# A change to a kernel

A Trainium2 kernel in Tile for eight cores. Each change is traced through the code before it is run; then its result is given, and at the end why.

## The inputs

From the reference program:

~~~python
kernel_name = 'mk_prb_d1_jaxref_r8_febe3a'
~~~

The reference program's inputs, by name, type and shape, before any split over the cores:

~~~text
L0_attn_x: bfloat16 [1, 1024, 256]
L0_attn_wq: bfloat16 [256, 256]
L0_attn_wk: bfloat16 [256, 256]
L0_attn_wv: bfloat16 [256, 256]
L0_attn_wo: bfloat16 [256, 256]
L0_ffn_gate_weight: bfloat16 [64, 256]
L0_ffn_w_gate: bfloat16 [64, 256, 96]
L0_ffn_w_up: bfloat16 [64, 256, 96]
L0_ffn_w_down: bfloat16 [64, 96, 256]
~~~

## The kernel

This version passes the check below.

~~~python
import numpy as np
import ml_dtypes
import concourse.bass as bass
from concourse import mybir
BF = mybir.dt.bfloat16
F32 = mybir.dt.float32
ACT = mybir.ActivationFunctionType
ALU = mybir.AluOpType
AX = mybir.AxisListType
PE = mybir.EngineType.PE
CORES = ("core_a", "core_b", "hbm")
GROUP = [list(range(8))]
def input_shard_spec():
    return {
        "L0_attn_x": (None, CORES, None),
        "L0_attn_wq": (CORES, None),
        "L0_attn_wk": (CORES, None),
        "L0_attn_wv": (CORES, None),
        "L0_attn_wo": (None, CORES),
        "L0_ffn_w_gate": (CORES, None, None),
        "L0_ffn_w_up": (CORES, None, None),
        "L0_ffn_w_down": (CORES, None, None),
    }
def _tables():
    ident = np.eye(128, dtype=np.float32)
    proj = np.zeros((128, 160), np.float32)
    for r in range(32):
        h, d = divmod(r, 16)
        swap, sign = r ^ 1, -1.0 if r % 2 == 0 else 1.0
        proj[32 + r, 32 * h + d] = 0.5
        proj[32 + swap, 32 * h + 16 + d] = 0.5 * sign
        proj[r, 64 + r] = 0.5
        proj[swap, 96 + r] = 0.5 * sign
        proj[64 + r, 128 + r] = 1.0
    selq = np.zeros((128, 128), np.float32)
    for c in range(128):
        row = 64 + c // 32 % 2 * 16 + c % 16
        selq[row, c] = 1.0
        selq[32 + row, c] = 1.0
    consts = np.concatenate([ident, proj, selq], axis=1)
    pos = np.arange(1024, dtype=np.float32)[:, None]
    inv = (10000.0 ** (-(np.arange(0, 16, 2, dtype=np.float32) / 16))).astype(np.float32)
    ang = (pos * inv).astype(np.float32)
    sin = np.repeat(np.sin(ang), 2, axis=1).T
    cos = np.repeat(np.cos(ang), 2, axis=1).T
    cs = np.concatenate([cos, sin] * 2 + [cos] * 2 + [sin] * 2, axis=0)
    return consts.astype(ml_dtypes.bfloat16), cs.astype(ml_dtypes.bfloat16)
SAFE = int(np.float32(np.exp(60.0)).view(np.int32))
ENGS = [mybir.EngineType.PE, mybir.EngineType.Activation, mybir.EngineType.DVE]
MORE = [mybir.EngineType.Pool, mybir.EngineType.SP]
def kernel(tc, ins, outs):
    nc = tc.nc
    with tc.manual_schedule():
        _kernel(tc, nc, ins, outs[0])
def _kernel(tc, nc, ins, out):
    x = ins["L0_attn_x"]
    gate = ins["L0_ffn_gate_weight"]
    consts_np, cs_np = _tables()
    consts_d = nc.inline_tensor(consts_np, name="consts_tab")
    cs_d = nc.inline_tensor(cs_np, name="rope_tab")
    wown = nc.dram_tensor("wown", [8, 8, 128], BF)
    with (
        tc.sbuf_pool(name="const", bufs=1) as cp,
        tc.sbuf_pool(name="work", bufs=1) as wp,
        tc.sbuf_pool(name="exps", bufs=4) as ep,
        tc.sbuf_pool(name="ffn", bufs=3) as fp,
        tc.psum_pool(name="po", bufs=1) as pop,
        tc.psum_pool(name="sc", bufs=4) as scp,
        tc.psum_pool(name="gu", bufs=3) as gup,
    ):
        def sc_tile(shape, dt=F32):
            return scp.tile(shape, dt, name="sc")
        def gu_tile(shape, dt=F32):
            return gup.tile(shape, dt, name="gu")
        xo = cp.tile([128, 256], BF, name="xo")
        cst = cp.tile([128, 416], BF, name="cst")
        cs = cp.tile([128, 1024], BF, name="cs")
        wqkv = cp.tile([96, 256], BF, name="wqkv")
        gw = cp.tile([64, 256], BF, name="gw")
        wo4 = cp.tile([128, 2, 4, 32], BF, name="wo4")
        wg = [cp.tile([128, 4, 2, 96], BF, name=f"wg{g}") for g in range(2)]
        wu = [cp.tile([128, 4, 2, 96], BF, name=f"wu{g}") for g in range(2)]
        wd = cp.tile([128, 2, 3, 256], BF, name="wd")
        wgp = cp.tile([128, 2, 2, 3, 4, 32], BF, name="wgp")
        wup = cp.tile([128, 2, 2, 3, 4, 32], BF, name="wup")
        va = cp.tile([128, 8, 2, 17], BF, name="va")
        eps = cp.tile([128, 1], F32, name="eps")
        warm = cp.tile([128, 512], BF, name="warm")
        xnA = cp.tile([128, 2, 8, 128], BF, name="xnA")
        xs = cp.tile([128, 8, 256], BF, name="xs")
        pieces = ((0, 2), (2, 2), (4, 2), (6, 1), (7, 1))
        recvs = [cp.tile([128, 9, 32 * n], BF, name=f"recv{t}") for t, n in pieces]
        fins = [cp.tile([128, 8, 32 * n], BF, name=f"fin{t}") for t, n in pieces]
        bigs = cp.tile([128, 8, 2], BF, name="bigs")
        pieces += ((0, 8),)
        again = len(pieces) - 1
        recvs.append(cp.tile([128, 9, 256], BF, name="recv_again"))
        fins.append(cp.tile([128, 8, 256], BF, name="fin_again"))
        shared = [xnA[:, 0, :, :], xnA[:, 1, :, :], xs[:], wown[:, :, :]] + [bigs[:]] + [t[:, 0:8, :] for t in recvs + fins]
        coll = tc.collective(replica_groups=GROUP, shared_outs=shared, sems=3 + len(pieces))
        def load_expert(eng, dst, name, g):
            eng.dma_start(out=dst[g][:],
                          in_=ins[name][4 * g:4 * g + 4, :, :].rearrange("e (p k) i -> p e k i", k=2))
        nc.sync.dma_start(out=xo[:], in_=x[0, :, :])
        nc.vector.memset(eps[:], 1e-5)
        tiny = wp.tile([128, 1], F32, name="tiny")
        nc.scalar.activation(out=tiny[:], in_=eps[:], func=ACT.Abs_reciprocal_sqrt)
        nc.scalar.dma_start(out=cst[:], in_=consts_d[:, :])
        load_expert(nc.sync, wg, "L0_ffn_w_gate", 0)
        nc.gpsimd.dma_start(out=gw[:], in_=gate[:, :])
        nc.scalar.dma_start(out=wqkv[32:64, :], in_=ins["L0_attn_wk"][:, :])
        nc.sync.dma_start(out=wqkv[0:32, :], in_=ins["L0_attn_wq"][:, :])
        nc.scalar.dma_start(out=wqkv[64:96, :], in_=ins["L0_attn_wv"][:, :])
        nc.sync.dma_start(out=cs[:], in_=cs_d[:, :])
        ident = cst[:, 0:128]
        projm = cst[0:96, 128:288]
        selq = cst[:, 288:416]
        nc.vector.memset(warm[:], 0.0)
        pid = nc.gpsimd.partition_id()
        nc.gpsimd.memset(va[:, :, :, 16], 1.0)
        later = cp.tile([128, 128], F32, name="later")
        cc = coll.__enter__()
        sems = list(cc.sems)
        used = {}
        def push(dst, src, tag, after=None, **how):
            sem = used[after] if after is not None else sems.pop(0)
            used[tag] = sem
            inc = cc.remote_dma_broadcast_einops(dst, src, remote_sem=sem, **how)
            cc.wait_inc(sem, inc, acquire=[dst])
        wps = pop.tile([128, 512], F32, name="po")
        def keep_warm(n, cols=512):
            for _ in range(n):
                nc.tensor.matmul(wps[:, 0:cols], lhsT=warm[:, 0:128],
                                 rhs=warm[:, 0:cols], start=True, stop=True)
        keep_warm(6)
        keep_warm(3, 128)
        st = wp.tile([128, 6], F32, name="st")
        mv = wp.tile([128, 2], F32, name="mv")
        rs = wp.tile([128, 1], F32, name="rs")
        nc.vector.bn_stats(out=st[:], in_=xo[:])
        nc.vector.bn_aggr(out=mv[:], in_=st[:])
        r0 = wp.tile([128, 1], F32, name="r0")
        nc.scalar.activation(out=r0[:], in_=mv[:, 1:2], func=ACT.Abs_reciprocal_sqrt, bias=eps[:, 0:1])
        nc.scalar.activation(out=tiny[:], in_=eps[:], func=ACT.Exp)
        xof = wp.tile([128, 256], F32, name="xof")
        xohl = wp.tile([128, 2, 256], BF, name="xohl")
        nc.vector.tensor_scalar(out=xohl[:, 0, :], in0=xo[:], scalar1=mv[:, 0:1], scalar2=r0[:, 0:1],
                                op0=ALU.subtract, op1=ALU.mult)
        nv = wp.tile([128, 2], F32, name="nv")
        nc.vector.tensor_scalar(out=nv[:, 0:1], in0=mv[:, 1:2], scalar1=1e-5, scalar2=-0.5, op0=ALU.add, op1=ALU.mult)
        nc.vector.tensor_scalar(out=nv[:, 1:2], in0=r0[:], scalar1=r0[:, 0:1], scalar2=nv[:, 0:1], op0=ALU.mult, op1=ALU.mult)
        xoT = wp.tile([128, 2, 2, 128], BF, name="xoT")
        for k in range(2):
            px = sc_tile([128, 128], BF)
            nc.tensor.transpose(px[:], xohl[:, 0, k::2], ident)
            nc.vector.tensor_copy(out=xoT[:, 0, k, :], in_=px[:])
        nc.vector.tensor_scalar(out=rs[:], in0=nv[:, 1:2], scalar1=1.5, scalar2=r0[:, 0:1], op0=ALU.add, op1=ALU.mult)
        nc.vector.tensor_scalar(out=xof[:], in0=xo[:], scalar1=mv[:, 0:1], scalar2=rs[:, 0:1],
                                op0=ALU.subtract, op1=ALU.mult)
        nc.vector.tensor_tensor(out=xohl[:, 1, :], in0=xof[:], in1=xohl[:, 0, :], op=ALU.subtract)
        for k in range(2):
            push(xnA[:, k, :, :], xoT[:, 0, k, :], f"xn{k}", repeat="R p t -> S p R t")
        nc.gpsimd.memset(wu[0][0:1, 0, 0, 0:1], 0.0)
        load_expert(nc.sync, wu, "L0_ffn_w_up", 0)
        load_expert(nc.sync, wg, "L0_ffn_w_gate", 1)
        load_expert(nc.sync, wu, "L0_ffn_w_up", 1)
        for a in range(2):
            nc.sync.dma_start(out=wo4[:, a, :, :],
                              in_=ins["L0_attn_wo"][128 * a:128 * a + 128, :].unsqueeze(1).broadcast_to([128, 4, 32]))
        for j in range(3):
            nc.sync.dma_start(
                out=wd[:, :, j, :],
                in_=ins["L0_ffn_w_down"][:, :, :].rearrange("(g e) (i j) h -> (e i) g j h", g=2, j=3)[:, :, j, :])
        def relayout(g):
            for src, dst in ((wg, wgp), (wu, wup)):
                if dst is wup and g == 0:
                    nc.gpsimd.memset(later[:], 0.0)
                    nc.gpsimd.affine_select(out=later[:], in_=later[:], pattern=[[-1, 128]], compare_op=ALU.is_ge,
                                            fill=-1e38, base=0, channel_multiplier=1)
                for k in range(2):
                    nc.gpsimd.tensor_copy(
                        out=dst[:, g, k, :, :, :],
                        in_=src[g][:, :, k, :].rearrange("p e (i j) -> p j e i", j=3))
        relayout(0)
        gwT = cp.tile([128, 2, 64], BF, name="gwT")
        pg = sc_tile([128, 2, 64], BF)
        for k in range(2):
            nc.tensor.transpose(pg[:, k, :], gw[:, k::2], ident[0:64, 0:64])
        nc.scalar.copy(out=gwT[:], in_=pg[:])
        wprj = cp.tile([128, 2, 160], BF, name="wprj")
        pw = sc_tile([128, 2, 160])
        for k in range(2):
            nc.tensor.matmul(pw[:, k, :], lhsT=wqkv[:, k::2], rhs=projm, start=(k == 0), stop=True,
                             skip_group_check=True)
        nc.scalar.copy(out=wprj[:], in_=pw[:])
        keep_warm(1)
        qT = cp.tile([128, 1024], BF, name="qT")
        kodd = cp.tile([128, 4, 128], BF, name="kodd")
        bqk = cp.tile([128, 1024], BF, name="bqk")
        def xn_of(k, hf):
            return xnA[:, k, 4 * hf:4 * hf + 4, :].rearrange("p a b -> p (a b)")
        def qk_raw(hf):
            lo = 512 * hf
            pq = sc_tile([128, 512])
            def mm(k):
                nc.tensor.matmul(pq[:], lhsT=wprj[:, k, 0:128], rhs=xn_of(k, hf), start=(k == 0), stop=(k == 1))
            return mm, lambda: nc.vector.tensor_tensor(out=bqk[:, lo:lo + 512], in0=pq[:], in1=cs[:, lo:lo + 512],
                                                       op=ALU.mult)
        px = sc_tile([128, 2, 128], BF)
        for k in range(2):
            nc.tensor.transpose(px[:, k, :], xohl[:, 1, k::2], ident)
        nc.scalar.copy(out=xoT[:, 1, :, :], in_=px[:])
        pl = sc_tile([128, 64])
        def logits(a):
            for k in range(2):
                nc.tensor.matmul(pl[:], lhsT=xoT[:, a, k, :], rhs=gwT[:, k, :], start=(a + k == 0), stop=(a + k == 2))
        logits(0)
        (mm0, raw0), (mm1, raw1) = qk_raw(0), qk_raw(1)
        mm0(0)
        mm1(0)
        logits(1)
        lg = wp.tile([128, 64], F32, name="lg")
        nc.vector.tensor_copy(out=lg[:], in_=pl[:])
        m8 = wp.tile([128, 8], F32, name="m8")
        nc.vector.max(out=m8[:], in_=lg[:])
        rest = wp.tile([128, 64], F32, name="rest")
        negm = wp.tile([128, 1], F32, name="negm")
        nc.vector.tensor_scalar(out=negm[:], in0=m8[:, 0:1], scalar1=-1.0, scalar2=None, op0=ALU.mult)
        nc.vector.match_replace(out=rest[:], in_to_replace=m8[:], in_values=lg[:], imm_value=-3e38)
        ea = wp.tile([128, 64], F32, name="ea")
        er = wp.tile([128, 64], F32, name="er")
        nc.scalar.activation(out=ea[:], in_=lg[:], func=ACT.Exp, bias=negm[:, 0:1])
        nc.scalar.activation(out=er[:], in_=rest[:], func=ACT.Exp, bias=negm[:, 0:1])
        wB = cp.tile([128, 2, 1024], BF, name="wB")
        def router_weights():
            es = wp.tile([128, 64], F32, name="es")
            den = wp.tile([128, 1], F32, name="den")
            nc.vector.tensor_tensor(out=es[:], in0=ea[:], in1=er[:], op=ALU.subtract)
            yield
            nc.vector.tensor_reduce(out=den[:], in_=es[:], axis=AX.X, op=ALU.add)
            yield
            rden = wp.tile([128, 1], F32, name="rden")
            nc.vector.reciprocal(out=rden[:], in_=den[:])
            yield
            wt = wp.tile([128, 64], BF, name="wt")
            nc.vector.tensor_scalar(out=wt[:], in0=es[:], scalar1=rden[:, 0:1], scalar2=0.5, op0=ALU.mult, op1=ALU.mult)
            yield wt
        def router_send(wt):
            pt = pop.tile([64, 128], BF, name="po")
            nc.tensor.transpose(pt[:], wt[:], ident)
            wT = cp.tile([64, 128], BF, name="wT")
            nc.vector.tensor_copy(out=wT[:], in_=pt[:])
            return wT
        def router_push(wT):
            push(wown[:, :, :], wT[:], "w", rearrange="R (S e) p -> S e R p")
            wf = wown[:, :, :].rearrange("e r p -> e (r p)")
            for g in range(2):
                for hf in range(2):
                    half = slice(512 * hf, 512 * hf + 512)
                    nc.sync.dma_start(out=wB[:, g, half],
                                      in_=wf[4 * g:4 * g + 4, half].unsqueeze(1).broadcast_to([4, 32, 512]))
        woT = cp.tile([128, 2, 128], BF, name="woT")
        def prepare_wo():
            pwo = sc_tile([128, 2, 128], BF)
            for a in range(2):
                nc.tensor.transpose(pwo[:, a, :], wo4[:, a, :, :].rearrange("p g f -> p (g f)"), ident)
            nc.scalar.copy(out=woT[:], in_=pwo[:])
        pos = []
        def values_proj(hf):
            if hf == 0:
                pos.append(pop.tile([128, 8, 32], F32, name="po"))
            pv = pos[0]
            for t in range(4 * hf, 4 * hf + 4):
                for k in range(2):
                    nc.tensor.matmul(pv[:, t, :], lhsT=xnA[:, k, t, :],
                                     rhs=wprj[:, k, 128:160], start=(t == 0 and k == 0), stop=(k == 1),
                                     skip_group_check=True)
        def values_copy():
            nc.scalar.copy(out=va[:, :, :, 0:16], in_=pos.pop()[:].rearrange("p t (h d) -> p t h d", h=2))
        def rope(hf):
            lo = 512 * hf
            pq = sc_tile([128, 512])
            nc.tensor.matmul(pq[:], lhsT=selq, rhs=bqk[:, lo:lo + 512], start=True, stop=True)
            return lambda: nc.scalar.copy(out=qT[:, lo:lo + 512], in_=pq[:])
        def copy_odd(hf, eng):
            mine = bqk[0:64, 512 * hf:512 * hf + 512].rearrange("p (a b t) -> p a b t", a=2, b=2)
            eng.tensor_copy(out=kodd[64:128, 2 * hf:2 * hf + 2, :], in_=mine[:, :, 1, :])
        def k_of(j, h):
            return kodd[64 + 32 * h:96 + 32 * h, j // 2, :] if j % 2 else bqk[32 * h:32 * h + 32, 128 * j:128 * j + 128]
        def scores(hf, js):
            q0 = 512 * hf
            units = []
            for j in js:
                qa = max(q0, 128 * j)
                sc = [sc_tile([128, 512]) for _ in range(2)]
                for h in range(2):
                    r0 = 32 * (h + 2 * (j % 2))
                    nc.tensor.matmul(sc[h][:, 0:q0 + 512 - qa], lhsT=k_of(j, h),
                                     rhs=qT[r0:r0 + 32, qa:q0 + 512], start=True, stop=True)
                units.append((hf, j, ep.tile([128, 2, 512], BF, name="ex", bufs=6), qa, sc))
            return units
        def exponents(hf, j, ex, qa, sc, between=lambda: None):
            w = 512 * hf + 512 - qa
            for h in range(2):
                nc.scalar.activation(out=ex[:, h, 0:w], in_=sc[h][:, 0:w], func=ACT.Exp)
                if h == 0:
                    between()
            if j >= 4 * hf:
                nc.gpsimd.affine_select(out=ex[:, :, 0:128], in_=ex[:, :, 0:128], pattern=[[0, 2], [1, 128]],
                                        compare_op=ALU.is_ge, fill=0.0, base=0, channel_multiplier=-1)
        ext = wp.tile([128, 2, 2, 4, 2], F32, name="ext")
        def spread_rows():
            big = wp.tile([128, 2], BF, name="big")
            nc.vector.tensor_reduce(out=big[:], in_=ext[:].rearrange("p s f t h -> p s (f t h)"), axis=AX.X, op=ALU.max)
            return big
        def spread_cores():
            most = wp.tile([128, 1], BF, name="most")
            nc.vector.tensor_reduce(out=most[:], in_=bigs[:].rearrange("p r f -> p (r f)"), axis=AX.X, op=ALU.max)
            return most
        def spread(most):
            pb = gu_tile([128, 128])
            nc.tensor.matmul(pb[:], lhsT=most[:].broadcast_to([128, 128]), rhs=ident, start=True, stop=True)
            top = wp.tile([1, 1], F32, name="top")
            nc.vector.tensor_reduce(out=top[:], in_=pb[0:1, :], axis=AX.X, op=ALU.max)
            return top
        def attended_with_max(hf):
            for i in range(4):
                t = 4 * hf + i
                n = 128 * (t + 1)
                for h in range(2):
                    sf = wp.tile([128, 1024], F32, name="sf")
                    for c in range(0, n, 512):
                        w = min(512, n - c)
                        ps = gu_tile([128, 512])
                        nc.tensor.matmul(ps[:, 0:w], lhsT=qT[32 * h:32 * h + 32, 128 * t:128 * t + 128],
                                         rhs=bqk[32 * h:32 * h + 32, c:c + w], start=True, stop=True)
                        nc.vector.tensor_copy(out=sf[:, c:c + w], in_=ps[:, 0:w])
                    nc.vector.tensor_tensor(out=sf[:, n - 128:n], in0=sf[:, n - 128:n], in1=later[:], op=ALU.add)
                    mx = wp.tile([128, 1], F32, name="mx")
                    nc.vector.tensor_reduce(out=mx[:], in_=sf[:, 0:n], axis=AX.X, op=ALU.max)
                    nc.vector.tensor_scalar(out=mx[:], in0=mx[:], scalar1=-1.0, scalar2=None, op0=ALU.mult)
                    eb = wp.tile([128, 1024], BF, name="eb")
                    nc.scalar.activation(out=eb[:, 0:n], in_=sf[:, 0:n], func=ACT.Exp, bias=mx[:, 0:1])
                    pt = gu_tile([128, 8, 128], BF)
                    for j in range(t + 1):
                        nc.tensor.transpose(pt[:, j, :], eb[:, 128 * j:128 * j + 128], ident)
                    et = wp.tile([128, 8, 128], BF, name="et")
                    nc.vector.tensor_copy(out=et[:, 0:t + 1, :], in_=pt[:, 0:t + 1, :])
                    pv = pop.tile([128, 17], F32, name="po")
                    for j in range(t + 1):
                        nc.tensor.matmul(pv[:], lhsT=et[:, j, :], rhs=va[:, j, h, :], start=(j == 0), stop=(j == t))
                    rm = wp.tile([128, 1], F32, name="rm")
                    nc.vector.reciprocal(out=rm[:], in_=pv[:, 16:17])
                    nc.vector.tensor_scalar(out=ats[hf][:, i, h, :], in0=pv[:, 0:16], scalar1=rm[:, 0:1],
                                            scalar2=None, op0=ALU.mult)
        def values(hf, j, ex, qa, sc):
            for i in range(4):
                if 4 * hf + i < j:
                    continue
                c0 = 512 * hf + 128 * i - qa
                for h in range(2):
                    nc.tensor.matmul(pos[0][:, hf, i, h, :], lhsT=ex[:, h, c0:c0 + 128], rhs=va[:, j, h, :],
                                     start=(hf == 0 and j == 0 and i == 0 and h == 0), stop=(j == 4 * hf + i),
                                     skip_group_check=True)
        def attended(hf, between=lambda: None):
            rd = ext[:, 0, hf, :, :]
            nc.vector.reciprocal(out=rd, in_=pos[0][:, hf, :, :, 16])
            nc.vector.tensor_copy(out=ext[:, 1, hf, :, :], in_=pos[0][:, hf, :, :, 16])
            between()
            at = wp.tile([128, 4, 2, 16], BF, name="at", bufs=2)
            nc.vector.tensor_tensor(out=at[:], in0=pos[0][:, hf, :, :, 0:16],
                                    in1=rd.unsqueeze(3).broadcast_to([128, 4, 2, 16]), op=ALU.mult)
            return at
        def wo_of(hf, i):
            rows = slice(32 * i, 32 * i + 32)
            return aTs[hf][rows, :], woT[rows, :, :].rearrange("f a j -> f (a j)")
        class Acc:
            def __init__(self, t, tiles):
                self.hf, self.i = divmod(t, 4)
                self.tiles = tiles
                self.left = [7] * len(tiles)
            def _add(self, lhsT, rhs, parts):
                for n in parts:
                    lo, hi = self.columns(n)
                    nc.tensor.matmul(self.tiles[n][:], lhsT=lhsT, rhs=rhs[:, lo:hi],
                                     start=self.left[n] == 7, stop=self.left[n] == 1)
                    self.left[n] -= 1
            def columns(self, n):
                ends = [0]
                for t in self.tiles:
                    ends.append(ends[-1] + t.shape[1])
                return ends[n:n + 2]
            def wo(self):
                self._add(*wo_of(self.hf, self.i), range(len(self.tiles)))
            def down(self, cs, halves=(0,)):
                for c in cs:
                    ch = chunks[6 * self.hf + c]
                    self._add(ch.hh[:, 128 * self.i:128 * self.i + 128], wd[:, ch.g, ch.j, :], halves)
        aTs = [wp.tile([128, 128], BF, name=f"aT{hf}") for hf in range(2)]
        def turned(hf, beside=None):
            if beside is None:
                pa = gu_tile([128, 128], BF)
                nc.tensor.transpose(pa[:], ats[hf][:].rearrange("p t h d -> p (t h d)"), ident)
                nc.scalar.copy(out=aTs[hf][:], in_=pa[:])
            else:
                nc.tensor.matmul(beside, lhsT=ats[hf][:].rearrange("p t h d -> p (t h d)"), rhs=ident, start=False,
                                 stop=True, skip_group_check=True)
                nc.vector.tensor_copy(out=aTs[hf][:], in_=beside)
        class Chunk:
            def __init__(self, hf, c, tiles):
                self.g, self.j = divmod(c, 3)
                self.hf, self.lo = hf, 512 * hf
                self.pg, self.pu = tiles
                self.hh = fp.tile([128, 512], BF, name="hh", bufs=12)
            def _mm(self, dst, w, ks=(0, 1)):
                for k in ks:
                    nc.tensor.matmul(dst, lhsT=w[:, self.g, k, self.j, :, :].rearrange("p e i -> p (e i)"),
                                     rhs=xn_of(k, self.hf), start=(k == 0), stop=(k == 1))
            def gate_part(self, k):
                if k == 0:
                    self.pg = self.pg()
                self._mm(self.pg, wgp, (k,))
            def tanh(self):
                self.sg = fp.tile([128, 512], BF, name="sg", bufs=4)
                nc.scalar.activation(out=self.sg[:], in_=self.pg, func=ACT.Tanh, scale=0.5)
            def gate(self):
                for k in range(2):
                    self.gate_part(k)
                self.tanh()
            def gated(self, a=0, b=512):
                if a == 0:
                    self.tg = fp.tile([128, 512], BF, name="tg", bufs=4)
                nc.vector.scalar_tensor_tensor(out=self.tg[:, a:b], in0=self.sg[:, a:b], scalar=1.0,
                                               in1=self.pg[:, a:b], op0=ALU.add, op1=ALU.mult)
            def up(self):
                self.pu = self.pu()
                self._mm(self.pu, wup)
            def product(self):
                self.sw = fp.tile([128, 512], BF, name="sw", bufs=7)
                nc.vector.tensor_tensor(out=self.sw[:], in0=self.tg[:], in1=self.pu, op=ALU.mult)
            def weigh(self, eng=None):
                (eng or nc.gpsimd).tensor_tensor(out=self.hh[:], in0=self.sw[:],
                                                 in1=wB[:, self.g, self.lo:self.lo + 512], op=ALU.mult)
            def weighed_up(self):
                self.sw = fp.tile([128, 512], BF, name="sw", bufs=7)
                nc.vector.tensor_tensor(out=self.sw[:], in0=wB[:, self.g, self.lo:self.lo + 512], in1=self.pu,
                                        op=ALU.mult)
            def late_product(self, a, b):
                nc.vector.tensor_tensor(out=self.hh[:, a:b], in0=self.tg[:, a:b], in1=self.sw[:, a:b], op=ALU.mult)
        def send_part(p, parts):
            push(recvs[p][:, 0:8, :], parts, f"part{p}", 'big' if p == again else None, rearrange="R p (S f) -> S p R f")
        def fold(p, eng):
            t0, n = pieces[p]
            f = 32 * n
            red = cp.tile([128, f], BF, name=f"red{p}")
            if eng is None:
                with nc.allow_low_precision(reason="summed in float32 and rounded once"):
                    nc.vector.tensor_reduce(out=red[:], in_=recvs[p][:].rearrange("p r f -> p f r"), axis=AX.X, op=ALU.add)
            else:
                pr = gu_tile([128, f])
                for r in (8, *range(8)):
                    nc.tensor.matmul(pr[:], lhsT=ident, rhs=recvs[p][:, r, :], start=(r == 8), stop=(r == 7))
                eng(out=red[:], in_=pr[:])
            return red
        def spread_out(p, red, eng):
            t0, n = pieces[p]
            push(fins[p][:], red[:], f"sum{p}", ("xn0", "part0", "w", "x", "part1", "part4")[p], repeat="R p f -> S p R f")
            eng.dma_start(
                out=out[0, 128 * t0:128 * (t0 + n), :].rearrange("(t p) d -> p t d", p=128),
                in_=fins[p][:].rearrange("p s f -> p (s f)").rearrange("p (t d) -> p t d", t=n))
        def gu_pair():
            return [lambda: gu_tile([128, 512])[:]] * 2
        chunks = [Chunk(n // 6, n % 6, gu_pair()) for n in range(12)]
        steps = [(0, 0)] + [st for c in range(11) for st in ((c + 1, 0), (c, 1))] + [(11, 1)]
        def step():
            c, s = steps.pop(0)
            if s == 0:
                chunks[c].gate()
                chunks[c].gated()
            else:
                chunks[c].up()
                chunks[c].product()
        for k in range(2):
            if k:
                mm0(k)
                mm1(k)
            for c in range(2):
                chunks[c].gate_part(k)
        router = router_weights()
        raw0()
        raw1()
        copy_odd(0, nc.vector)
        next(router)
        next(router)
        for c in range(2):
            chunks[c].tanh()
        ropes = []
        for hf in range(2):
            values_proj(hf)
            ropes.append(rope(hf))
        ropes[0]()
        next(router)
        ropes[1]()
        wt = next(router)
        values_copy()
        chunks[0].gated()
        chunks[0].up()
        quads = [(0, (0, 1)), (0, (2, 3))] + [(1, (j, j + 1)) for j in range(0, 8, 2)]
        first = scores(*quads[0])
        chunks[0].product()
        wT = router_send(wt)
        chunks[1].gated()
        relayout(1)
        router_push(wT)
        del steps[:3]
        ats = [None, None]
        before = []
        rows = []
        late = [lambda: rows.append(spread_rows())]
        weighed = iter(range(12))
        def attend():
            if not before:
                return
            if not pos:
                bank = pop.tile([128, 400], F32, name="po")
                pos.append(bank[:, 0:272].rearrange("p (f t h d) -> p f t h d", f=2, t=4, h=2))
                pos.append(bank[:, 272:400])
            unit = before.pop(0)
            values(*unit)
            hf, j = unit[:2]
            if j == 4 * hf + 3:
                ats[hf] = attended(hf, *(late if hf else ()))
        per_quad = [2, 4, 3, 3, 4, 3]
        for n, (hf, js) in enumerate(quads):
            apart = n in (1, 3)
            units = scores(hf, js[:1 if apart else 2]) if n else first
            if n not in (2, 4):
                exponents(*units[0])
                step()
            else:
                exponents(*units[0], step)
            if apart:
                units += scores(hf, js[1:])
            exponents(*units[1])
            attend()
            step()
            attend()
            if n == 4:
                turned(0, pos[1])
            if n == 0:
                copy_odd(1, nc.gpsimd)
            if n == 1:
                prepare_wo()
                push(xs[:], xo[:], "x", repeat="R p f -> S p R f")
            for _ in range(per_quad[n] - 2):
                step()
            before += units
            for i in range((0, 3, 2, 2, 1, 2)[n]):
                chunks[next(weighed)].weigh()
        def own_x(p):
            t, w = pieces[p]
            tokens = xs[:, t:t + w, :].rearrange("p t d -> p (t d)")
            nc.gpsimd.tensor_copy(out=recvs[p][:, 8, :], in_=tokens[:, bass.ds(pid * (32 * w), 32 * w)])
        part = cp.tile([128, 8, 256], BF, name="part")
        acc = [Acc(t, [sc_tile([128, 256])]) for t in range(4)]
        def send(p):
            t0, n = pieces[p]
            send_part(p, part[:, t0:t0 + n, :].rearrange("p t d -> p (t d)"))
        copies = nc.scalar.copy, nc.vector.tensor_copy
        def evacuate(t, eng):
            eng(out=part[:, t, :], in_=acc[t].tiles[0][:])
        for a in acc:
            a.wo()
        acc[0].down(range(6))
        evacuate(0, copies[0])
        step()
        attend()
        attend()
        acc[1].down(range(6))
        evacuate(1, copies[0])
        push(bigs[:], rows[0][:], "big", "xn1", repeat="R p f -> S p R f")
        send(0)
        for p in range(again):
            own_x(p)
        chunks[10].weigh(nc.vector)
        step()
        reds = [fold(0, None)]
        spread_out(0, reds[0], nc.sync)
        chunks[11].weigh(nc.vector)
        most = spread_cores()
        acc[2].down(range(6))
        evacuate(2, copies[0])
        turned(1)
        acc += [Acc(t, [sc_tile([128, 256])]) for t in (4, 5, 6)] + [Acc(7, [gu_tile([128, w]) for w in (192, 64)])]
        acc[3].down(range(6))
        evacuate(3, copies[0])
        send(1)
        for a in acc[4:]:
            a.wo()
        acc[4].down(range(6))
        top = spread(most)
        evacuate(4, copies[0])
        acc[5].down(range(6))
        evacuate(5, copies[0])
        send(2)
        reds.append(fold(1, None))
        spread_out(1, reds[1], nc.sync)
        acc[6].down(range(6))
        evacuate(6, copies[0])
        send(3)
        for h in range(2):
            acc[7].down(range(6), (h,))
            lo, hi = acc[7].columns(h)
            copies[1 - h](out=part[:, 7, lo:hi], in_=acc[7].tiles[h][:])
        send(4)
        def finish(p):
            reds.append(fold(p, copies[0] if p < 4 else None))
            spread_out(p, reds[p], (nc.sync, nc.scalar)[p == 3])
        finish(2)
        finish(3)
        reg = nc.values_load(top[:].bitcast(mybir.dt.int32), engines=ENGS,
                             skip_runtime_bounds_check_because="only compared")
        with tc.If(reg > SAFE, preferred_fallthrough_block=False):
            for hf in range(2):
                attended_with_max(hf)
                turned(hf)
        finish(4)
        reg = nc.values_load(top[:].bitcast(mybir.dt.int32), engines=ENGS + MORE,
                             skip_runtime_bounds_check_because="only compared")
        with tc.If(reg > SAFE, preferred_fallthrough_block=False):
            whole = cp.tile([128, 8, 256], BF, name="whole")
            own_x(again)
            for t in range(0, 8, 2):
                hf = t // 4
                bank = sc_tile([128, 2, 256])
                for i in range(2):
                    u = t % 4 + i
                    nc.tensor.matmul(bank[:, i, :], *wo_of(hf, u), start=(i == 0), stop=False,
                                     skip_group_check=True)
                    for c in range(6):
                        ch = chunks[6 * hf + c]
                        nc.tensor.matmul(bank[:, i, :], lhsT=ch.hh[:, 128 * u:128 * u + 128],
                                         rhs=wd[:, ch.g, ch.j, :], start=False, stop=(c == 5), skip_group_check=True)
                copies[t // 2 % 2](out=whole[:, t:t + 2, :], in_=bank[:])
            send_part(again, whole[:].rearrange("p t d -> p (t d)"))
            spread_out(again, fold(again, nc.vector.tensor_copy), nc.sync)
        coll.__exit__(None, None, None)
~~~

## The check

Each version is built for the chip and then run in the instruction-level simulator with its race detector on. The run must end, and the outputs must be finite and agree with the reference within bounds. A version can fail by a data race, a semaphore race, a deadlock, NaN or inf, wrong values, a read of memory that it has not written, or a refusal by the build. The simulator fills memory that was never written with NaN and refuses most reads of bytes that still belong to an earlier tile. Tile gives a tile its slot at its first write; tiles of one tag take their slots in the order in which the code first writes them, while other ready work may be reordered; a deadlock over slots is found when the kernel is built. The race detector takes semaphore waits and drains, with what follows from them, as order. Queue order serves between TensorE's matmuls and transposes, except in the row-tile case below; on another engine it does not order a compute instruction's write after an earlier compute instruction's read, whatever the distance. It also counts as data races, when nothing orders them, two engines on one PSUM bank and 32-partition quadrant, reads included; two matmuls from different row tiles of one tiling mode into one bank and quadrant; and two Pool instructions in which different Q7 cores both read or both write the same 16 partitions, the cores being counted from each operand's start partition. A wait on an engine's compute instruction covers its earlier compute instructions. Most reads of SBUF or PSUM bytes last written under another tensor's name are refused, padding included.

## Change 1, to the kernel above

~~~diff
--- before.py
+++ after.py
@@ -620,14 +620,14 @@
         finish(3)
         reg = nc.values_load(top[:].bitcast(mybir.dt.int32), engines=ENGS,
                              skip_runtime_bounds_check_because="only compared")
-        with tc.If(reg > SAFE, preferred_fallthrough_block=False):
+        with tc.If(reg > 5, preferred_fallthrough_block=False):
             for hf in range(2):
                 attended_with_max(hf)
                 turned(hf)
         finish(4)
         reg = nc.values_load(top[:].bitcast(mybir.dt.int32), engines=ENGS + MORE,
                              skip_runtime_bounds_check_because="only compared")
-        with tc.If(reg > SAFE, preferred_fallthrough_block=False):
+        with tc.If(reg > 5, preferred_fallthrough_block=False):
             whole = cp.tile([128, 8, 256], BF, name="whole")
             own_x(again)
             for t in range(0, 8, 2):
~~~

### Trace

1. Hunk one, first `tc.If`: the literal `SAFE` becomes 5; the block runs `attended_with_max(hf)` and `turned(hf)` on PE, Activation and DVE, touching tags sf, mx, eb, et, rm, `gu`, `po`, `ats`, `aTs`. Hunk two, second `tc.If`: the same literal; the block touches `whole`, `recvs[5]`, `fins[5]`, `sc`, `gu`, `red5`, the semaphores of "big" and "part4", and `out`. No shape or tag changes.

2. Is the branch taken, and on every core alike? `ext` holds the denominators and their reciprocals. `top` is the maximum of both over rows and cores, so about 1 or more, and its bits are near 0x3f800000 or above. That exceeds 5. `bigs` is gathered from all eight cores, so all eight take both blocks. SAFE was the bits of exp(60); the block bodies are emitted either way, so slots and space do not move.

3. Does the first block stay on its engines? `ENGS` is PE, Activation, DVE; the body uses `nc.tensor`, `nc.vector` and `nc.scalar` only. `later` comes from Pool in `relayout(0)`, by memset and affine_select, long before.

4. Values, t=0, h=0: n=128, one `ps`, w=128. `qT[0:32, 0:128]` against `bqk[0:32, 0:128]` is the even-j pairing of `k_of`. For t=7, h=1: n=1024, c=0 and 512, rows 32:64. `selq` depends on `c // 32 % 2`, so rows 0:64 serve all keys, odd j included. `sf[:, 0:n]` is wholly written before the reduce.

5. Mask: `pattern=[[-1, 128]]` with multiplier 1 keeps p - i >= 0, query p against key i, else -1e38. After the max is subtracted, exp gives 0. The diagonal is always kept, so the denominator is at least about 1: no NaN.

6. `pt` is 8·128·2 = 2048 bytes, one bank; 0..t are transposed and exactly `0:t + 1` copied. `pv` accumulates j=0..t with start at 0. Column 16 is the ones column of `va`. `ats` comes out in the layout `attended` used.

7. PSUM reuse: `po` has one slot, but each `pv` is read by DVE before its successor. `gu` has three, and each `ps` or `pt` is drained by DVE. Row tiles 0 and 32 (h=0, 1) meet a `gu` slot only after the DVE read has released it, and that wait also covers the earlier matmul.

8. `turned(hf)` without `beside` rewrites `aTs[hf]` through `gu`. Earlier readers are the `acc` wo matmuls; Tile tracks the write after read.

9. Second block, `bank` for t=0: u=0 uses rows 0:32 with start, then six K=128 matmuls, then u=1 uses rows 32:64 of `aTs[0]` into the same bank and quadrants. Are two row tiles unordered there? Between them stand full-height matmuls, which use every row group and are not another row tile of that mode. Queue order joins wo(0) to these and these to wo(1), and the tensor engine page of the Trainium skill says matmuls start and complete in program order. Residual doubt remains on how the detector treats the pair.

10. Accumulation there: start clears the bank's bits once; i=1 begins with start False on clear columns and overwrites, which is the PSUM page's disjoint-column idiom. All twelve `hh` tiles survive, `bufs=12`.

11. Semaphores: nine exist, spent on xn0, xn1, w, x, part0..part4. part5 reuses xn1 after "big". Can a peer's part5 reach a core still waiting for big? The sender's `whole` needs DVE copies (t=2, 6), which follow `fold(4, None)` on DVE, which needs part4 from that core. That core's part4 needs its DVE copy of `acc[7]`, after `spread_cores`. Closed.

12. sum5 reuses part4's semaphore: a core sends it after receiving everyone's part5, and each part5 follows that core's DVE wait for part4. Closed by the same `whole` copies.

13. Data: `own_x(5)` takes `bass.ds(pid * 256, 256)` of 2048 columns into row 8; remote writes fill rows 0:8. `fold` sums nine rows by identity matmul, and `fins[5]` index S is token tile t. The final DMA rewrites `out` after the pieces, a tracked write after write, with equal values up to rounding.

14. Weighing: the change forces a second, complete calculation that reads only written data. The riskiest access is the two wo matmuls in one `bank`, closed by the intervening K=128 `hh` matmuls. The forecast is a pass, with a PSUM race as the main alternative.

Verdict before the run: it passes the check (chance of passing: 72 in 100).

### Result

The version failed with a data race.

~~~text
concourse.bass_interp.WorkerRaceCondition: Worker process crashed during simulation: 1 (exit code 1), 2 (exit code 1), 3 (exit code 1), 4 (exit code 1), 5 (exit code 1), 6 (exit code 1), 7 (exit code 1), 8 (exit code 1)
Worker 1 raised bass_rust.PsumBankConflict: PSUM bank conflict (core 0): PE WRITE(sc_1284) and the earlier PE WRITE(sc_1284) both use PSUM bank 3, partitions 0-31, and nothing orders them: the earlier instruction is PE instruction #892 and engine PE is only synchronized with PE instructions through #888. PSUM collision: two Tensor Engine matmuls from different row tiles (stationary operands at SBUF partitions 0 and 32, tiling mode 32x128) write the same PSUM bank quadrant (partitions 0-127 and 0-127) without ordering. The PE array runs different row tiles of one tiling mode concurrently; on tr [cut]
Prior Instruction I-1285 :  PE Matmult out=[dt.float32@sc_1284_set:[[512, 128], [1, 256]]] in=[dt.bfloat16@woT_262_set:[[256, 32], [1, 256]], dt.bfloat16@aT0_264_set:[[128, 32], [1, 128]]] start_tensor_calc=True stop_tensor_calc=False tile_size=(32, 128) tile_position=(0, 0) ldweights=False  layer=timed_kernel
Current Instruction I-1292 :  PE Matmult out=[dt.float32@sc_1284_set+256:[[512, 128], [1, 256]]] in=[dt.bfloat16@woT_262_set+8192:[[256, 32], [1, 256]], dt.bfloat16@aT0_264_set+4096:[[128, 32], [1, 128]]] start_tensor_calc=False stop_tensor_calc=False tile_size=(32, 128) tile_position=(32, 0) ldweights=False  layer=timed_kernel
Prior Instruction Traceback:
File "kernel.py", line 54, in kernel
_kernel(tc, nc, ins, outs[0])
File "kernel.py", line 638, in _kernel
nc.tensor.matmul(bank[:, i, :], *wo_of(hf, u), start=(i == 0), stop=False,
~~~

## Trying a fix

Step 9 names this pair but wrongly clears it. Both writes go to `sc_1284`, PSUM bank 3. Prior I-1285, PE instruction #892, is the matmul on `wo_of(0, 0)`, position (0, 0). Current I-1292, at offset +256, uses rows 32:64, position (32, 0). PE is synchronized only through #888. The six K=128 matmuls between them supply queue order, which does not serve across row tiles; disjoint columns do not help, since the conflict is per bank and quadrant. The message is cut after "on tr". The second `reg > 5` merely makes this old code run. A repair can give each row tile its own PSUM tile, or put a wait or an explicit drain between them. All four `t` rounds share the slip and one loop; `Acc` and `scores` already use separate tiles.

~~~diff
--- before.py
+++ after.py
@@ -633,14 +633,13 @@
             for t in range(0, 8, 2):
                 hf = t // 4
-                bank = sc_tile([128, 2, 256])
                 for i in range(2):
                     u = t % 4 + i
-                    nc.tensor.matmul(bank[:, i, :], *wo_of(hf, u), start=(i == 0), stop=False,
-                                     skip_group_check=True)
+                    bank = sc_tile([128, 256])
+                    nc.tensor.matmul(bank[:], *wo_of(hf, u), start=True, stop=False)
                     for c in range(6):
                         ch = chunks[6 * hf + c]
-                        nc.tensor.matmul(bank[:, i, :], lhsT=ch.hh[:, 128 * u:128 * u + 128],
-                                         rhs=wd[:, ch.g, ch.j, :], start=False, stop=(c == 5), skip_group_check=True)
-                copies[t // 2 % 2](out=whole[:, t:t + 2, :], in_=bank[:])
+                        nc.tensor.matmul(bank[:], lhsT=ch.hh[:, 128 * u:128 * u + 128],
+                                         rhs=wd[:, ch.g, ch.j, :], start=False, stop=(c == 5))
+                    copies[t // 2 % 2](out=whole[:, t + i, :], in_=bank[:])
             send_part(again, whole[:].rearrange("p t d -> p (t d)"))
             spread_out(again, fold(again, nc.vector.tensor_copy), nc.sync)
~~~

Each `bank` now holds one row tile and one accumulation group with its own start. A reused `sc` slot waits for the copy out, which has waited for the earlier matmuls, so row tiles never meet unordered. Eight tiles rotate through four slots, and no pool grows. DVE still copies for t=2 and 6, so the semaphore order of part5 and sum5 stands. The main risk is a fault in the never-run tail, behind the first one. Chance of passing: 83 in 100.

The patched version passed the check.

The run confirms that the patch cures the fault while both blocks still run: each `bank` now holds one row tile, and the forecast's worry about the rest of that block did not come true. Four copies into `whole` become eight, and two token tiles no longer share a bank. The passing kernel keeps the same lines behind `reg > SAFE` and needs a repair there too to pass this check with that branch taken. The patched version was not run on a chip.

## Why change 1 failed

The deciding rule is the stated check's: queue order serves between TensorE's matmuls and transposes, "except in the row-tile case below", that of two matmuls from different row tiles of one tiling mode into one bank and quadrant. Before the change, `reg > SAFE` was false, so these lines never ran.

On a chip the outcome is unclear. The PSUM page of the Trainium skill says that colliding row tiles raise an error or give silently wrong sums; whether the full-height matmuls between prevent an overlap was not tried.

The trace in hindsight. Step 9 went wrong. It found the exact pair, then closed it with "Queue order joins wo(0) to these and these to wo(1)", leaving "Residual doubt". The assumption was that full-height matmuls in between chain the two row tiles. The failing loop holds no copy or other wait between i=0 and i=1: `copies[t // 2 % 2]` comes only after both. The program order that step 9 takes from the tensor engine page is an order of starts and an order of ends, not a start after an earlier end; the same page shows row tiles starting about 4 ns apart.

Step 14 then rested the pass on that closure. Step 7 had the right form for `gu`: a DVE read between the two row tiles closes it. The patched version does the same for `sc`, with the copy to `whole` before a slot is reused. The reuse orders in steps 11 and 12 hold.

To carry over. When a change makes a formerly untaken branch run, check each PSUM bank and quadrant written there for matmuls of one tiling mode whose stationary operands start at different row tiles. Under this check, full-height matmuls between them do not order the pair. A wait between them does, and a separate bank per row tile, reused only after its evacuation, removes the conflict.
